# A change to a kernel

A Trainium2 kernel in Tile for eight cores. Each change is traced through the code before it is run; then its result is given, and at the end why.

## The inputs

From the reference program:

~~~python
kernel_name = 'mk_decoder_postln_d1_seqx_r8_eeaa58'
~~~

The reference program's inputs, by name, type and shape, before any split over the cores:

~~~text
x: bfloat16 [16, 128, 256]
ctx_2048: bfloat16 [16, 128, 256]
L0_attn_wq: bfloat16 [256, 256]
L0_attn_wk: bfloat16 [256, 256]
L0_attn_wv: bfloat16 [256, 256]
L0_attn_wo: bfloat16 [256, 256]
L0_attn_inv_freq: bfloat16 [8]
L0_xattn_time_decay: bfloat16 [256]
L0_xattn_time_first: bfloat16 [256]
L0_ffn_w1: bfloat16 [704, 256]
L0_ffn_w2: bfloat16 [704, 256]
L0_ffn_w3: bfloat16 [256, 704]
~~~

## The kernel

This version passes the check below.

~~~python
from concourse import mybir
from concourse.masks import make_identity
import concourse.bass as bass
F32 = mybir.dt.float32
BF = mybir.dt.bfloat16
FP16 = mybir.dt.float16
ALU = mybir.AluOpType
ACT = mybir.ActivationFunctionType
AX = mybir.AxisListType
GROUPS = [list(range(8))]
CORES = ("core_a", "core_b", "hbm")
NEG = -30000.0
RND = 1536.0
WN = 704.0 * 256.0
def input_shard_spec():
    return {
        "x": (CORES, None, None),
        "ctx_2048": (CORES, None, None),
        "L0_ffn_w1": (CORES, None),
        "L0_ffn_w2": (CORES, None),
        "L0_ffn_w3": (None, CORES),
    }
def kernel(tc, ins, outs):
    nc = tc.nc
    out = outs[0]
    V, S, G, T = nc.vector, nc.scalar, nc.gpsimd, nc.tensor
    from contextlib import ExitStack
    es = ExitStack()
    with es:
        cp = es.enter_context(tc.tile_pool(name="const", bufs=1))
        wp = es.enter_context(tc.tile_pool(name="work", bufs=2))
        pp_ = es.enter_context(tc.tile_pool(name="ps", bufs=2, space=bass.MemoryType.PSUM))
        def ps(shape, dt=F32, tag="ps", bufs=None):
            return pp_.tile(shape, dt, name=tag, tag=tag, bufs=bufs)
        S.preload_act_table_set("natural_log_exp_and_others")
        idf = cp.tile([128, 128], F32, name="idf")
        make_identity(nc, idf[:])
        idb = cp.tile([128, 128], BF, name="idb")
        V.tensor_copy(idb[:], idf[:])
        idh = cp.tile([128, 128], FP16, name="idh")
        V.tensor_copy(idh[:], idf[:])
        xs = cp.tile([128, 2, 256], BF, name="xs")
        wn = cp.tile([128, 4, 2, 256], BF, name="wn")
        cx = cp.tile([128, 2, 256], BF, name="cx")
        w12 = cp.tile([88, 2, 256], BF, name="w12")
        w3 = cp.tile([128, 2, 88], BF, name="w3")
        tdf = cp.tile([4, 128], BF, name="tdf")
        def wload(i, n):
            nc.sync.dma_start(out=wn[:, i], in_=ins["L0_attn_" + n].rearrange("(c p) f -> p c f", p=128))
        nc.sync.dma_start(out=xs[:], in_=ins["x"].rearrange("b t c -> t b c"))
        wload(0, "wq")
        wload(1, "wk")
        wload(2, "wv")
        nc.sync.dma_start(out=w12[:, 0], in_=ins["L0_ffn_w1"][:, :])
        nc.sync.dma_start(out=w12[:, 1], in_=ins["L0_ffn_w2"][:, :])
        nc.sync.dma_start(out=w3[:], in_=ins["L0_ffn_w3"].rearrange("(c p) f -> p c f", p=128))
        wload(3, "wo")
        nc.sync.dma_start(out=cx[:], in_=ins["ctx_2048"].rearrange("b t c -> t b c"))
        nc.sync.dma_start(out=tdf[0:2], in_=ins["L0_xattn_time_decay"].rearrange("(c p) -> c p", p=128))
        nc.sync.dma_start(out=tdf[2:4], in_=ins["L0_xattn_time_first"].rearrange("(c p) -> c p", p=128))
        part = cp.tile([128, 4], F32, name="part")
        G.memset(part[:], 0.0)
        ones = cp.tile([128, 128], F32, name="ones")
        G.memset(ones[:], 1.0)
        mhalf = cp.tile([128, 1], F32, name="mhalf")
        G.memset(mhalf[:], -0.5)
        eps = cp.tile([128, 1], F32, name="eps")
        G.memset(eps[:], 1e-5)
        wsend = cp.tile([128, 608], BF, name="wsend")
        G.memset(wsend[:, 352:608], 0.0)
        pm, EE, E1 = [], [], []
        for b in range(2):
            pm.append(cp.tile([128, 2, 129], F32, name=f"pm{b}"))
            EE.append(cp.tile([128, 4, 2, 130], FP16, name=f"EE{b}"))
            E1.append(cp.tile([128, 2, 2, 130], FP16, name=f"E1{b}"))
            G.memset(pm[b][:, :, 0:1], NEG)
            G.memset(EE[b][:, :, :, 0:2], 0.0)
            G.memset(E1[b][:, :, :, 0:2], 0.0)
        parts = cp.tile([128, 8, 4], F32, name="parts")
        wall = cp.tile([128, 8, 608], BF, name="wall")
        every = [cp.tile([128, 8, 256], BF, name=f"every{b}") for b in range(2)]
        mine = [cp.tile([128, 256], BF, name=f"mine{b}") for b in range(2)]
        cc = es.enter_context(tc.collective(
            replica_groups=GROUPS, shared_outs=[parts[:], wall[:], every[0][:], every[1][:]], sems=4))
        def gather(k, dst, src):
            inc = cc.remote_dma_broadcast_einops(dst, src, remote_sem=cc.sems[k], repeat="R p f -> S p R f")
            cc.wait_inc(cc.sems[k], inc, acquire=[dst])
        xT = cp.tile([128, 2, 2, 128], BF, name="xT")
        p = ps([128, 2, 2, 128], BF, "tp")
        for b in range(2):
            for c in range(2):
                T.transpose(p[:, b, c], xs[:, b, c * 128:(c + 1) * 128], idb[:])
        S.copy(xT[:], p[:])
        wT = cp.tile([128, 2, 1024], BF, name="wT")
        def wtrans(i):
            p = ps([128, 2, 2, 128], BF, "tp")
            for c in range(2):
                for oc in range(2):
                    T.transpose(p[:, c, oc], wn[:, i, oc, c * 128:(c + 1) * 128], idb[:])
            dst = wT[:, :, i * 256:(i + 1) * 256]
            if i == 2:
                V.tensor_copy(dst.rearrange("p c (d t) -> p c d t", d=16),
                              p[:].rearrange("p c o f -> p c (o f)").rearrange("p c (t d) -> p c d t", d=16))
            elif i == 1:
                V.tensor_copy(dst, p[:].rearrange("p c o f -> p c (o f)"))
            else:
                S.copy(dst, p[:].rearrange("p c o f -> p c (o f)"))
        for i in range(3):
            wtrans(i)
        wmean = cp.tile([128, 4], F32, name="wmean")
        wscale = cp.tile([128, 4], F32, name="wscale")
        wk = cp.tile([128, 4], F32, name="wk")
        vT = cp.tile([128, 2, 2, 128], FP16, name="vT")
        wdec = cp.tile([128, 2], F32, name="wdec")
        rows = cp.tile([4, 128], FP16, name="rows")
        def weight_sums():
            junk = cp.tile([128, 256], BF, name="junk")
            S.activation(junk[0:88, :], w12[:, 0], ACT.Abs, accum_out=part[0:88, 0:1])
            S.activation(junk[0:88, :], w12[:, 1], ACT.Abs, accum_out=part[0:88, 1:2])
            S.activation(junk[:, 0:176], w3[:].rearrange("p c f -> p (c f)"), ACT.Abs, accum_out=part[:, 2:3])
            gather(0, parts[:], part[:])
        def late_weights():
            wtrans(3)
            p = ps([128, 2, 2, 128], BF, "tp")
            for b in range(2):
                for c in range(2):
                    T.transpose(p[:, b, c], cx[:, b, c * 128:(c + 1) * 128], idb[:])
            S.copy(vT[:], p[:])
            p = ps([128, 4], BF, "tp")
            T.transpose(p[:], tdf[:], idb[0:4, 0:4])
            S.activation(wdec[:], p[:, 0:2], ACT.Exp)
            V.tensor_scalar(wdec[:], wdec[:], -1.0, None, ALU.mult)
            er = cp.tile([2, 128], F32, name="er")
            S.activation(er[:], tdf[0:2], ACT.Exp)
            V.tensor_copy(rows[:], tdf[:])
            V.tensor_scalar(rows[0:2], er[:], 60000.0, None, ALU.min)
        def ternarise():
            sp = ps([128, 8, 4], F32, "tp")
            T.matmul(sp[:].rearrange("p r f -> p (r f)"), lhsT=ones[:], rhs=parts[:].rearrange("p r f -> p (r f)"),
                     start=True, stop=True)
            V.tensor_reduce(wmean[:], sp[:].rearrange("p r f -> p f r"), axis=AX.X, op=ALU.add)
            V.tensor_scalar(wmean[:], wmean[:], 1.0 / WN, 1e-5, ALU.mult, ALU.max)
            V.reciprocal(wscale[:], wmean[:])
            V.tensor_scalar(wk[:], wmean[:], 1.0 / 127.0, None, ALU.mult)
            t12 = cp.tile([88, 2, 256], FP16, name="t12")
            t3 = cp.tile([128, 176], FP16, name="t3")
            for i in range(2):
                S.activation(t12[:, i], w12[:, i], ACT.Copy, scale=wscale[0:88, i:i + 1], bias=RND)
            S.activation(t3[:], w3[:].rearrange("p c f -> p (c f)"), ACT.Copy, scale=wscale[:, 2:3], bias=RND)
            V.tensor_scalar(t12[:], t12[:], RND - 1, RND + 1, ALU.max, ALU.min)
            V.tensor_scalar(t3[:], t3[:], RND - 1, RND + 1, ALU.max, ALU.min)
            p = ps([128, 4, 128], FP16, "tp")
            for i in range(2):
                for c in range(2):
                    T.transpose(p[:, 2 * i + c, 0:88], t12[:, i, c * 128:(c + 1) * 128], idh[0:88, 0:88])
            S.activation(wsend[:, 0:352].rearrange("p (a f) -> p a f", a=4), p[:, :, 0:88], ACT.Copy, bias=-RND)
            p = ps([88, 2, 128], FP16, "tp")
            for c in range(2):
                T.transpose(p[:, c], t3[:, c * 88:(c + 1) * 88], idh[:])
            S.activation(wsend[0:88, 352:608], p[:].rearrange("p c f -> p (c f)"), ACT.Copy, bias=-RND)
            gather(1, wall[:], wsend[:])
        def stats(z):
            st = wp.tile([128, 6], F32, name="st")
            V.bn_stats(st[:], z)
            mv = wp.tile([128, 2], F32, name="mv")
            V.bn_aggr(mv[:], st[:])
            return mv
        def norm_act(z, dst):
            mv = stats(z)
            rs = wp.tile([128, 1], F32, name="rs")
            S.activation(rs[:], mv[:, 1:2], ACT.Ln, bias=eps[:])
            S.activation(rs[:], rs[:], ACT.Exp, scale=-0.5)
            nb = wp.tile([128, 1], F32, name="nb")
            V.tensor_scalar(nb[:], mv[:, 0:1], rs[:], -1.0, ALU.mult, ALU.mult)
            S.activation(dst, z, ACT.Identity, scale=rs[:], bias=nb[:])
        def norm_pow(z, dst):
            mv = stats(z)
            rs = wp.tile([128, 1], F32, name="rs")
            V.tensor_scalar(mv[:, 1:2], mv[:, 1:2], 1e-5, None, ALU.add)
            G.tensor_tensor(rs[:], mv[:, 1:2], mhalf[:], ALU.pow)
            V.tensor_scalar(dst, z, mv[:, 0:1], rs[:], ALU.subtract, ALU.mult)
        def tile_stages(b):
            qk = ps([128, 512], F32, "big", 4)
            for c in range(2):
                T.matmul(qk[:], lhsT=xT[:, b, c], rhs=wT[:, c, 0:512], start=c == 0, stop=c == 1)
            qs = wp.tile([128, 512], FP16, name="qs")
            S.copy(qs[:], qk[:])
            vp = ps([128, 256], F32, "big", 4)
            for c in range(2):
                T.matmul(vp[:], lhsT=xT[:, b, c], rhs=wT[:, c, 512:768], start=c == 0, stop=c == 1)
            vs = wp.tile([128, 256], FP16, name="vs")
            S.copy(vs[:], vp[:])
            yield
            q4 = qs[:, 0:256].rearrange("p (h d) -> p h d", h=16).unsqueeze(2).to_broadcast([128, 16, 16, 16])
            k4 = qs[:, 256:512].rearrange("p (t d) -> p t d", t=16).unsqueeze(1).to_broadcast([128, 16, 16, 16])
            pr = wp.tile([128, 16, 16, 16], BF, name="pr")
            V.tensor_tensor(pr[:], q4, k4, ALU.mult)
            sps = ps([128, 16, 16], F32, "acc")
            for d in range(16):
                T.matmul(sps[:].rearrange("p h t -> p (h t)"), lhsT=idb[:],
                         rhs=pr[:, :, :, d].rearrange("p h t -> p (h t)"), start=d == 0, stop=d == 15)
            yield
            mx = wp.tile([128, 16], F32, name="mx")
            V.tensor_reduce(mx[:], sps[:], axis=AX.X, op=ALU.max)
            sd = wp.tile([128, 16, 16], F32, name="sd")
            V.tensor_tensor(sd[:], sps[:], mx[:].unsqueeze(2).to_broadcast([128, 16, 16]), ALU.subtract)
            ex = wp.tile([128, 16, 16], F32, name="ex")
            S.activation(ex[:], sd[:], ACT.Exp, scale=0.25)
            sm = wp.tile([128, 16], F32, name="sm")
            V.tensor_reduce(sm[:], ex[:], axis=AX.X, op=ALU.add)
            V.reciprocal(sm[:], sm[:])
            pb = wp.tile([128, 16, 16], FP16, name="pb")
            V.tensor_tensor(pb[:], ex[:], sm[:].unsqueeze(2).to_broadcast([128, 16, 16]), ALU.mult)
            yield
            pr2 = wp.tile([128, 16, 16, 16], FP16, name="pr2")
            V.tensor_tensor(pr2[:], pb[:].unsqueeze(2).to_broadcast([128, 16, 16, 16]),
                            vs[:].rearrange("p (d t) -> p d t", d=16).unsqueeze(1).to_broadcast([128, 16, 16, 16]),
                            ALU.mult)
            p2 = pr2[:].rearrange("p h d t -> p (h d) t")
            ap_ = ps([128, 2, 128], F32, "acc")
            for c in range(2):
                for t in range(16):
                    T.matmul(ap_[:, c], lhsT=p2[:, c * 128:(c + 1) * 128, t], rhs=idh[:], start=t == 0, stop=t == 15)
            aT = wp.tile([128, 2, 128], FP16, name="aT")
            S.copy(aT[:], ap_[:])
            z1 = ps([128, 256], F32, "acc")
            T.matmul(z1[:], lhsT=idb[:], rhs=xs[:, b], start=True, stop=False)
            for c in range(2):
                T.matmul(z1[:], lhsT=aT[:, c], rhs=wT[:, c, 768:1024], start=False, stop=c == 1)
            yield
            x1 = wp.tile([128, 256], FP16, name="x1")
            norm_act(z1[:], x1[:])
            yield
            kT = ps([128, 2, 128], F32, "tp")
            for c in range(2):
                T.matmul(kT[:, c], lhsT=x1[:, c * 128:(c + 1) * 128], rhs=idh[:], start=True, stop=True)
            kx = ps([128, 2, 2, 128], F32, "tp")
            for j in range(2):
                for c in range(2):
                    T.matmul(kx[:, j, c], lhsT=x1[:, c * 128:(c + 1) * 128], rhs=idh[:], start=True, stop=False)
                    T.matmul(kx[:, j, c], lhsT=rows[:], rhs=idh[0:4, 2 * j + c:2 * j + c + 1].to_broadcast([4, 128]),
                             start=False, stop=True)
            for c in range(2):
                V.tensor_tensor_scan(pm[b][:, c, 1:129], wdec[:, c:c + 1].to_broadcast([128, 128]), kT[:, c],
                                     NEG, ALU.add, ALU.max)
            yield
            xx = wp.tile([128, 2, 2, 128], FP16, name="xx")
            V.tensor_tensor(xx[:], kx[:], pm[b][:, :, 0:128].unsqueeze(1).to_broadcast([128, 2, 2, 128]), ALU.subtract)
            rr = wp.tile([128, 2, 2, 2, 128], FP16, name="rr")
            V.tensor_scalar(rr[:, 0], xx[:], 0.0, None, ALU.min)
            V.tensor_scalar(rr[:, 1], xx[:], 0.0, None, ALU.max)
            ee, e1 = EE[b], E1[b]
            ev = ee[:].rearrange("p (a s) c t -> p s a c t", s=2)
            for j in range(2):
                S.activation(ev[:, 1, j, :, 2:130], rr[:, 0, j], ACT.Exp)
                S.activation(e1[:, j, :, 2:130], rr[:, 1, j], ACT.Exp, scale=-1.0)
                V.tensor_tensor(ev[:, 0, j, :, 2:130], ev[:, 1, j, :, 2:130], vT[:, b], ALU.mult)
            yield
            ab = wp.tile([128, 2, 260], FP16, name="ab")
            fe = e1[:, 0].rearrange("p c t -> p (c t)")
            for j in (1, 0):
                V.tensor_tensor_scan(ab[:, j, 0:259], fe[:, 1:260], ee[:, j].rearrange("p c t -> p (c t)")[:, 1:260],
                                     0.0, ALU.mult, ALU.add)
            abv = ab[:].rearrange("p s (c t) -> p s c t", c=2)[:, :, :, 0:128]
            nd = wp.tile([128, 2, 2, 128], FP16, name="nd")
            for j in (1, 0):
                V.tensor_tensor(nd[:, j], abv[:, j], e1[:, 1, :, 2:130], ALU.mult)
                V.tensor_tensor(nd[:, j], nd[:, j], ee[:, 2 + j, :, 2:130], ALU.add)
            ld = wp.tile([128, 2, 128], F32, name="ld")
            S.activation(ld[:], nd[:, 1], ACT.Ln)
            rc = wp.tile([128, 2, 128], FP16, name="rc")
            S.activation(rc[:], ld[:], ACT.Exp, scale=-1.0)
            yT = wp.tile([128, 2, 128], FP16, name="yT")
            V.tensor_tensor(yT[:], nd[:, 0], rc[:], ALU.mult)
            z2 = ps([128, 256], F32, "acc")
            for c in range(2):
                cs = slice(c * 128, (c + 1) * 128)
                T.matmul(z2[:, cs], lhsT=idh[:], rhs=x1[:, cs], start=True, stop=False)
                T.matmul(z2[:, cs], lhsT=yT[:, c], rhs=idh[:], start=False, stop=True)
            yield
            x2 = wp.tile([128, 256], F32, name="x2")
            norm_act(z2[:], x2[:])
            if b == 1:
                S.preload_act_table_set("silu_and_others")
            yield
            am = wp.tile([128, 1], F32, name="am")
            V.tensor_reduce(am[:], x2[:], axis=AX.X, op=ALU.max, apply_absolute_value=True)
            inv = wp.tile([128, 1], F32, name="inv")
            V.tensor_scalar(inv[:], am[:], 1e-5, 1.0 / 127.0, ALU.max, ALU.mult)
            sc = wp.tile([128, 1], F32, name="sc")
            V.reciprocal(sc[:], inv[:])
            xq = wp.tile([128, 256], FP16, name="xq")
            V.tensor_scalar(xq[:], x2[:], sc[:], RND, ALU.mult, ALU.add)
            a12 = wp.tile([128, 2], F32, name="a12")
            V.tensor_tensor(a12[:], wmean[:, 0:2], inv[:].to_broadcast([128, 2]), ALU.mult)
            a2q = wp.tile([128, 1], F32, name="a2q")
            V.tensor_scalar(a2q[:], a12[:, 1:2], 127.0, None, ALU.mult)
            p = ps([128, 2, 128], FP16, "tp")
            for c in range(2):
                T.transpose(p[:, c], xq[:, c * 128:(c + 1) * 128], idh[:])
            xqT = wp.tile([128, 2, 128], BF, name="xqT")
            S.activation(xqT[:], p[:], ACT.Copy, bias=-RND)
            hp = [[ps([128, 4, 88], F32, "big", 4) for _ in range(2)] for _ in range(2)]
            for g in range(2):
                for i in range(2):
                    for c in range(2):
                        o = (2 * i + c) * 88
                        T.matmul(hp[i][g][:], lhsT=xqT[:, c], rhs=wall[:, 4 * g:4 * g + 4, o:o + 88],
                                 start=c == 0, stop=c == 1)
            yield
            sl = wp.tile([128, 2, 4, 88], F32, name="sl")
            gg = wp.tile([128, 2, 4, 88], F32, name="gg")
            for g in range(2):
                S.activation(sl[:, g], hp[0][g][:], ACT.Silu, scale=a12[:, 0:1])
                V.tensor_tensor(gg[:, g], sl[:, g], hp[1][g][:], ALU.mult)
            am2 = wp.tile([128, 1], F32, name="am2")
            V.tensor_reduce(am2[:], gg[:], axis=AX.XYZ, op=ALU.max, apply_absolute_value=True)
            inv2 = wp.tile([128, 1], F32, name="inv2")
            V.tensor_scalar(inv2[:], am2[:], a12[:, 1:2], 1e-5, ALU.mult, ALU.max)
            sg = wp.tile([128, 1], F32, name="sg")
            V.reciprocal(sg[:], inv2[:])
            V.tensor_tensor(sg[:], sg[:], a2q[:], ALU.mult)
            f3 = wp.tile([128, 1], F32, name="f3")
            V.tensor_tensor(f3[:], inv2[:], wk[:, 2:3], ALU.mult)
            hq = wp.tile([128, 2, 4, 88], FP16, name="hq")
            V.tensor_scalar(hq[:, 0], gg[:, 0], sg[:], RND, ALU.mult, ALU.add)
            S.activation(hq[:, 1], gg[:, 1], ACT.Copy, scale=sg[:], bias=RND)
            yield
            hT = wp.tile([88, 2, 4, 128], BF, name="hT")
            for g in range(2):
                p = ps([88, 4, 128], FP16, "tp")
                for r in range(4):
                    T.transpose(p[:, r], hq[:, g, r], idh[:])
                if g == 0:
                    V.tensor_scalar(hT[:, g], p[:], RND, None, ALU.subtract)
                else:
                    S.activation(hT[:, g], p[:], ACT.Copy, bias=-RND)
            yp = ps([128, 256], F32, "acc")
            for r in range(8):
                T.matmul(yp[:], lhsT=hT[:, r // 4, r % 4], rhs=wall[0:88, r, 352:608], start=r == 0, stop=r == 7)
            yield
            z3 = wp.tile([128, 256], F32, name="z3")
            V.scalar_tensor_tensor(z3[:], yp[:], f3[:], x2[:], ALU.mult, ALU.add)
            norm_pow(z3[:], mine[b][:])
            gather(2 + b, every[b][:], mine[b][:])
            nc.sync.dma_start(out=out.rearrange("(r b) t c -> b t r c", b=2)[b], in_=every[b][:])
            yield
        gens = [tile_stages(0), tile_stages(1)]
        plan = {1: weight_sums, 3: late_weights, 5: ternarise}
        step = 0
        done = [False, False]
        while not all(done):
            for b in range(2):
                if not done[b]:
                    try:
                        next(gens[b])
                    except StopIteration:
                        done[b] = True
                step += 1
                if step in plan:
                    plan[step]()
~~~

## The check

Each version is built for the chip and then run in the instruction-level simulator with its race detector on. The run must end, and the outputs must be finite and agree with the reference within bounds. A version can fail by a data race, a semaphore race, a deadlock, NaN or inf, wrong values, a read of memory that it has not written, or a refusal by the build. The simulator fills memory that was never written with NaN and refuses most reads of bytes that still belong to an earlier tile. Tile gives a tile its slot at its first write; tiles of one tag take their slots in the order in which the code first writes them, while other ready work may be reordered; a deadlock over slots is found when the kernel is built. The race detector takes semaphore waits and drains, with what follows from them, as order. Queue order serves between TensorE's matmuls and transposes, except in the row-tile case below; on another engine it does not order a compute instruction's write after an earlier compute instruction's read, whatever the distance. It also counts as data races, when nothing orders them, two engines on one PSUM bank and 32-partition quadrant, reads included; two matmuls from different row tiles of one tiling mode into one bank and quadrant; and two Pool instructions in which different Q7 cores both read or both write the same 16 partitions, the cores being counted from each operand's start partition. A wait on an engine's compute instruction covers its earlier compute instructions. Most reads of SBUF or PSUM bytes last written under another tensor's name are refused, padding included.

## Change 1, to the kernel above

~~~diff
--- before.py
+++ after.py
@@ -32,13 +32,7 @@
         pp_ = es.enter_context(tc.tile_pool(name="ps", bufs=2, space=bass.MemoryType.PSUM))
         def ps(shape, dt=F32, tag="ps", bufs=None):
             return pp_.tile(shape, dt, name=tag, tag=tag, bufs=bufs)
-        S.preload_act_table_set("natural_log_exp_and_others")
-        idf = cp.tile([128, 128], F32, name="idf")
-        make_identity(nc, idf[:])
-        idb = cp.tile([128, 128], BF, name="idb")
-        V.tensor_copy(idb[:], idf[:])
-        idh = cp.tile([128, 128], FP16, name="idh")
-        V.tensor_copy(idh[:], idf[:])
+        dt16 = lambda shape, name: cp.tile(shape, FP16, name=name)
         xs = cp.tile([128, 2, 256], BF, name="xs")
         wn = cp.tile([128, 4, 2, 256], BF, name="wn")
         cx = cp.tile([128, 2, 256], BF, name="cx")
@@ -55,17 +49,19 @@
         nc.sync.dma_start(out=w12[:, 1], in_=ins["L0_ffn_w2"][:, :])
         nc.sync.dma_start(out=w3[:], in_=ins["L0_ffn_w3"].rearrange("(c p) f -> p c f", p=128))
         wload(3, "wo")
-        nc.sync.dma_start(out=cx[:], in_=ins["ctx_2048"].rearrange("b t c -> t b c"))
         nc.sync.dma_start(out=tdf[0:2], in_=ins["L0_xattn_time_decay"].rearrange("(c p) -> c p", p=128))
         nc.sync.dma_start(out=tdf[2:4], in_=ins["L0_xattn_time_first"].rearrange("(c p) -> c p", p=128))
+        nc.sync.dma_start(out=cx[:], in_=ins["ctx_2048"].rearrange("b t c -> t b c"))
+        idb = cp.tile([128, 128], BF, name="idb")
+        make_identity(nc, idb[:])
+        idh = cp.tile([128, 128], FP16, name="idh")
+        make_identity(nc, idh[:])
         part = cp.tile([128, 4], F32, name="part")
         G.memset(part[:], 0.0)
         ones = cp.tile([128, 128], F32, name="ones")
         G.memset(ones[:], 1.0)
         mhalf = cp.tile([128, 1], F32, name="mhalf")
         G.memset(mhalf[:], -0.5)
-        eps = cp.tile([128, 1], F32, name="eps")
-        G.memset(eps[:], 1e-5)
         wsend = cp.tile([128, 608], BF, name="wsend")
         G.memset(wsend[:, 352:608], 0.0)
         pm, EE, E1 = [], [], []
@@ -82,31 +78,31 @@
         mine = [cp.tile([128, 256], BF, name=f"mine{b}") for b in range(2)]
         cc = es.enter_context(tc.collective(
             replica_groups=GROUPS, shared_outs=[parts[:], wall[:], every[0][:], every[1][:]], sems=4))
+        es.enter_context(tc.manual_schedule(engines={V.engine, S.engine, T.engine}))
+        S.preload_act_table_set("natural_log_exp_and_others")
         def gather(k, dst, src):
             inc = cc.remote_dma_broadcast_einops(dst, src, remote_sem=cc.sems[k], repeat="R p f -> S p R f")
             cc.wait_inc(cc.sems[k], inc, acquire=[dst])
         xT = cp.tile([128, 2, 2, 128], BF, name="xT")
-        p = ps([128, 2, 2, 128], BF, "tp")
-        for b in range(2):
-            for c in range(2):
-                T.transpose(p[:, b, c], xs[:, b, c * 128:(c + 1) * 128], idb[:])
-        S.copy(xT[:], p[:])
         wT = cp.tile([128, 2, 1024], BF, name="wT")
-        def wtrans(i):
-            p = ps([128, 2, 2, 128], BF, "tp")
+        def wtrans(i, tag, bufs, eng):
+            p = ps([128, 2, 2, 128], BF, tag, bufs)
             for c in range(2):
                 for oc in range(2):
                     T.transpose(p[:, c, oc], wn[:, i, oc, c * 128:(c + 1) * 128], idb[:])
             dst = wT[:, :, i * 256:(i + 1) * 256]
+            src = p[:].rearrange("p c o f -> p c (o f)")
             if i == 2:
-                V.tensor_copy(dst.rearrange("p c (d t) -> p c d t", d=16),
-                              p[:].rearrange("p c o f -> p c (o f)").rearrange("p c (t d) -> p c d t", d=16))
-            elif i == 1:
-                V.tensor_copy(dst, p[:].rearrange("p c o f -> p c (o f)"))
-            else:
-                S.copy(dst, p[:].rearrange("p c o f -> p c (o f)"))
-        for i in range(3):
-            wtrans(i)
+                dst = dst.rearrange("p c (d t) -> p c d t", d=16)
+                src = src.rearrange("p c (t d) -> p c d t", d=16)
+            (S.copy if eng is S else V.tensor_copy)(dst, src)
+        p = ps([128, 2, 2, 128], BF, "big", 4)
+        for b in range(2):
+            for c in range(2):
+                T.transpose(p[:, b, c], xs[:, b, c * 128:(c + 1) * 128], idb[:])
+        S.copy(xT[:], p[:])
+        wtrans(0, "big", 4, V)
+        wtrans(1, "big", 4, S)
         wmean = cp.tile([128, 4], F32, name="wmean")
         wscale = cp.tile([128, 4], F32, name="wscale")
         wk = cp.tile([128, 4], F32, name="wk")
@@ -120,41 +116,42 @@
             S.activation(junk[:, 0:176], w3[:].rearrange("p c f -> p (c f)"), ACT.Abs, accum_out=part[:, 2:3])
             gather(0, parts[:], part[:])
         def late_weights():
-            wtrans(3)
-            p = ps([128, 2, 2, 128], BF, "tp")
+            wtrans(3, "tp1", 1, S)
+            p = ps([128, 2, 2, 128], BF, "tp0", 1)
             for b in range(2):
                 for c in range(2):
                     T.transpose(p[:, b, c], cx[:, b, c * 128:(c + 1) * 128], idb[:])
             S.copy(vT[:], p[:])
-            p = ps([128, 4], BF, "tp")
+            p = ps([128, 4], BF, "tp1", 1)
             T.transpose(p[:], tdf[:], idb[0:4, 0:4])
             S.activation(wdec[:], p[:, 0:2], ACT.Exp)
-            V.tensor_scalar(wdec[:], wdec[:], -1.0, None, ALU.mult)
+            G.tensor_scalar(wdec[:], wdec[:], -1.0, None, ALU.mult)
             er = cp.tile([2, 128], F32, name="er")
             S.activation(er[:], tdf[0:2], ACT.Exp)
-            V.tensor_copy(rows[:], tdf[:])
-            V.tensor_scalar(rows[0:2], er[:], 60000.0, None, ALU.min)
+            G.tensor_copy(rows[:], tdf[:])
+            G.tensor_scalar(rows[0:2], er[:], 60000.0, None, ALU.min)
         def ternarise():
-            sp = ps([128, 8, 4], F32, "tp")
+            sp = ps([128, 8, 4], F32, "tp1", 1)
             T.matmul(sp[:].rearrange("p r f -> p (r f)"), lhsT=ones[:], rhs=parts[:].rearrange("p r f -> p (r f)"),
                      start=True, stop=True)
             V.tensor_reduce(wmean[:], sp[:].rearrange("p r f -> p f r"), axis=AX.X, op=ALU.add)
             V.tensor_scalar(wmean[:], wmean[:], 1.0 / WN, 1e-5, ALU.mult, ALU.max)
             V.reciprocal(wscale[:], wmean[:])
-            V.tensor_scalar(wk[:], wmean[:], 1.0 / 127.0, None, ALU.mult)
+            G.tensor_scalar(wk[:], wmean[:], 1.0 / 127.0, None, ALU.mult)
             t12 = cp.tile([88, 2, 256], FP16, name="t12")
             t3 = cp.tile([128, 176], FP16, name="t3")
             for i in range(2):
                 S.activation(t12[:, i], w12[:, i], ACT.Copy, scale=wscale[0:88, i:i + 1], bias=RND)
             S.activation(t3[:], w3[:].rearrange("p c f -> p (c f)"), ACT.Copy, scale=wscale[:, 2:3], bias=RND)
-            V.tensor_scalar(t12[:], t12[:], RND - 1, RND + 1, ALU.max, ALU.min)
-            V.tensor_scalar(t3[:], t3[:], RND - 1, RND + 1, ALU.max, ALU.min)
-            p = ps([128, 4, 128], FP16, "tp")
+            G.tensor_scalar(t12[:], t12[:], RND - 1, RND + 1, ALU.max, ALU.min)
+            G.tensor_scalar(t3[:], t3[:], RND - 1, RND + 1, ALU.max, ALU.min)
+            yield
+            p = ps([128, 4, 128], FP16, "tp1", 1)
             for i in range(2):
                 for c in range(2):
                     T.transpose(p[:, 2 * i + c, 0:88], t12[:, i, c * 128:(c + 1) * 128], idh[0:88, 0:88])
             S.activation(wsend[:, 0:352].rearrange("p (a f) -> p a f", a=4), p[:, :, 0:88], ACT.Copy, bias=-RND)
-            p = ps([88, 2, 128], FP16, "tp")
+            p = ps([88, 2, 128], FP16, "tp0", 1)
             for c in range(2):
                 T.transpose(p[:, c], t3[:, c * 88:(c + 1) * 88], idh[:])
             S.activation(wsend[0:88, 352:608], p[:].rearrange("p c f -> p (c f)"), ACT.Copy, bias=-RND)
@@ -164,86 +161,92 @@
             V.bn_stats(st[:], z)
             mv = wp.tile([128, 2], F32, name="mv")
             V.bn_aggr(mv[:], st[:])
-            return mv
+            rs = wp.tile([128, 2], F32, name="rs")
+            G.tensor_scalar(rs[:, 1:2], mv[:, 1:2], 1e-5, None, ALU.add)
+            G.tensor_tensor(rs[:, 0:1], rs[:, 1:2], mhalf[:], ALU.pow)
+            return mv, rs
         def norm_act(z, dst):
-            mv = stats(z)
-            rs = wp.tile([128, 1], F32, name="rs")
-            S.activation(rs[:], mv[:, 1:2], ACT.Ln, bias=eps[:])
-            S.activation(rs[:], rs[:], ACT.Exp, scale=-0.5)
+            mv, rs = stats(z)
             nb = wp.tile([128, 1], F32, name="nb")
-            V.tensor_scalar(nb[:], mv[:, 0:1], rs[:], -1.0, ALU.mult, ALU.mult)
-            S.activation(dst, z, ACT.Identity, scale=rs[:], bias=nb[:])
-        def norm_pow(z, dst):
-            mv = stats(z)
-            rs = wp.tile([128, 1], F32, name="rs")
-            V.tensor_scalar(mv[:, 1:2], mv[:, 1:2], 1e-5, None, ALU.add)
-            G.tensor_tensor(rs[:], mv[:, 1:2], mhalf[:], ALU.pow)
-            V.tensor_scalar(dst, z, mv[:, 0:1], rs[:], ALU.subtract, ALU.mult)
+            G.scalar_tensor_tensor(nb[:], mv[:, 0:1], -1.0, rs[:, 0:1], ALU.mult, ALU.mult)
+            yield 'n'
+            S.activation(dst, z, ACT.Identity, scale=rs[:, 0:1], bias=nb[:])
+        def norm_dve(z, dst):
+            mv, rs = stats(z)
+            V.tensor_scalar(dst, z, mv[:, 0:1], rs[:, 0:1], ALU.subtract, ALU.mult)
+        DQ = [(0, 4, V), (4, 8, V), (8, 12, V), (12, 16, G)]
+        acc = lambda b, shape: ps(shape, F32, f"acc{b}", 1)
         def tile_stages(b):
             qk = ps([128, 512], F32, "big", 4)
             for c in range(2):
                 T.matmul(qk[:], lhsT=xT[:, b, c], rhs=wT[:, c, 0:512], start=c == 0, stop=c == 1)
             qs = wp.tile([128, 512], FP16, name="qs")
-            S.copy(qs[:], qk[:])
+            S.copy(qs[:, 0:256], qk[:, 0:256])
+            V.tensor_copy(qs[:, 256:512], qk[:, 256:512])
+            yield 'qk'
             vp = ps([128, 256], F32, "big", 4)
             for c in range(2):
                 T.matmul(vp[:], lhsT=xT[:, b, c], rhs=wT[:, c, 512:768], start=c == 0, stop=c == 1)
             vs = wp.tile([128, 256], FP16, name="vs")
             S.copy(vs[:], vp[:])
-            yield
+            yield 'v'
             q4 = qs[:, 0:256].rearrange("p (h d) -> p h d", h=16).unsqueeze(2).to_broadcast([128, 16, 16, 16])
             k4 = qs[:, 256:512].rearrange("p (t d) -> p t d", t=16).unsqueeze(1).to_broadcast([128, 16, 16, 16])
-            pr = wp.tile([128, 16, 16, 16], BF, name="pr")
-            V.tensor_tensor(pr[:], q4, k4, ALU.mult)
-            sps = ps([128, 16, 16], F32, "acc")
+            pr = wp.tile([128, 4, 16, 16, 4], BF, name="pr")
+            for i, (a, z, eng) in enumerate(DQ):
+                eng.tensor_tensor(pr[:, i], q4[:, :, :, a:z], k4[:, :, :, a:z], ALU.mult)
+            yield 'm1'
+            sps = acc(b, [128, 16, 16])
             for d in range(16):
                 T.matmul(sps[:].rearrange("p h t -> p (h t)"), lhsT=idb[:],
-                         rhs=pr[:, :, :, d].rearrange("p h t -> p (h t)"), start=d == 0, stop=d == 15)
-            yield
+                         rhs=pr[:, d // 4, :, :, d % 4].rearrange("p h t -> p (h t)"), start=d == 0, stop=d == 15)
+            yield 'm1pe'
             mx = wp.tile([128, 16], F32, name="mx")
             V.tensor_reduce(mx[:], sps[:], axis=AX.X, op=ALU.max)
             sd = wp.tile([128, 16, 16], F32, name="sd")
             V.tensor_tensor(sd[:], sps[:], mx[:].unsqueeze(2).to_broadcast([128, 16, 16]), ALU.subtract)
             ex = wp.tile([128, 16, 16], F32, name="ex")
             S.activation(ex[:], sd[:], ACT.Exp, scale=0.25)
+            yield 'sm'
             sm = wp.tile([128, 16], F32, name="sm")
             V.tensor_reduce(sm[:], ex[:], axis=AX.X, op=ALU.add)
             V.reciprocal(sm[:], sm[:])
             pb = wp.tile([128, 16, 16], FP16, name="pb")
             V.tensor_tensor(pb[:], ex[:], sm[:].unsqueeze(2).to_broadcast([128, 16, 16]), ALU.mult)
-            yield
-            pr2 = wp.tile([128, 16, 16, 16], FP16, name="pr2")
-            V.tensor_tensor(pr2[:], pb[:].unsqueeze(2).to_broadcast([128, 16, 16, 16]),
-                            vs[:].rearrange("p (d t) -> p d t", d=16).unsqueeze(1).to_broadcast([128, 16, 16, 16]),
-                            ALU.mult)
-            p2 = pr2[:].rearrange("p h d t -> p (h d) t")
-            ap_ = ps([128, 2, 128], F32, "acc")
-            for c in range(2):
-                for t in range(16):
-                    T.matmul(ap_[:, c], lhsT=p2[:, c * 128:(c + 1) * 128, t], rhs=idh[:], start=t == 0, stop=t == 15)
+            pr2 = wp.tile([128, 4, 16, 16, 4], FP16, name="pr2")
+            for i, (a, z, eng) in enumerate(DQ):
+                eng.tensor_tensor(pr2[:, i], pb[:, :, a:z].unsqueeze(2).to_broadcast([128, 16, 16, 4]),
+                                  vs[:].rearrange("p (d t) -> p d t", d=16)[:, :, a:z].unsqueeze(1).to_broadcast([128, 16, 16, 4]),
+                                  ALU.mult)
+            yield 'm2'
+            ap_ = [ps([128, 128], F32, f"acc{b}", 1), ps([128, 128], F32, f"tp{b}", 1)]
+            for t in range(16):
+                p2 = pr2[:, t // 4].rearrange("p h d t -> p (h d) t")
+                for c in range(2):
+                    T.matmul(ap_[c][:], lhsT=p2[:, c * 128:(c + 1) * 128, t % 4], rhs=idh[:], start=t == 0, stop=t == 15)
             aT = wp.tile([128, 2, 128], FP16, name="aT")
-            S.copy(aT[:], ap_[:])
-            z1 = ps([128, 256], F32, "acc")
+            for c in range(2):
+                S.copy(aT[:, c], ap_[c][:])
+            z1 = acc(b, [128, 256])
             T.matmul(z1[:], lhsT=idb[:], rhs=xs[:, b], start=True, stop=False)
             for c in range(2):
                 T.matmul(z1[:], lhsT=aT[:, c], rhs=wT[:, c, 768:1024], start=False, stop=c == 1)
-            yield
+            yield 'm2pe'
             x1 = wp.tile([128, 256], FP16, name="x1")
-            norm_act(z1[:], x1[:])
-            yield
-            kT = ps([128, 2, 128], F32, "tp")
+            yield from norm_act(z1[:], x1[:])
+            kT = acc(b, [128, 2, 128])
             for c in range(2):
                 T.matmul(kT[:, c], lhsT=x1[:, c * 128:(c + 1) * 128], rhs=idh[:], start=True, stop=True)
-            kx = ps([128, 2, 2, 128], F32, "tp")
+            kx = ps([128, 2, 2, 128], F32, f"tp{b}", 1)
             for j in range(2):
                 for c in range(2):
                     T.matmul(kx[:, j, c], lhsT=x1[:, c * 128:(c + 1) * 128], rhs=idh[:], start=True, stop=False)
                     T.matmul(kx[:, j, c], lhsT=rows[:], rhs=idh[0:4, 2 * j + c:2 * j + c + 1].to_broadcast([4, 128]),
                              start=False, stop=True)
+            yield 'x1'
             for c in range(2):
                 V.tensor_tensor_scan(pm[b][:, c, 1:129], wdec[:, c:c + 1].to_broadcast([128, 128]), kT[:, c],
                                      NEG, ALU.add, ALU.max)
-            yield
             xx = wp.tile([128, 2, 2, 128], FP16, name="xx")
             V.tensor_tensor(xx[:], kx[:], pm[b][:, :, 0:128].unsqueeze(1).to_broadcast([128, 2, 2, 128]), ALU.subtract)
             rr = wp.tile([128, 2, 2, 2, 128], FP16, name="rr")
@@ -251,11 +254,11 @@
             V.tensor_scalar(rr[:, 1], xx[:], 0.0, None, ALU.max)
             ee, e1 = EE[b], E1[b]
             ev = ee[:].rearrange("p (a s) c t -> p s a c t", s=2)
-            for j in range(2):
-                S.activation(ev[:, 1, j, :, 2:130], rr[:, 0, j], ACT.Exp)
-                S.activation(e1[:, j, :, 2:130], rr[:, 1, j], ACT.Exp, scale=-1.0)
-                V.tensor_tensor(ev[:, 0, j, :, 2:130], ev[:, 1, j, :, 2:130], vT[:, b], ALU.mult)
-            yield
+            S.activation(ev[:, 1, :, :, 2:130], rr[:, 0], ACT.Exp)
+            S.activation(e1[:, :, :, 2:130], rr[:, 1], ACT.Exp, scale=-1.0)
+            yield 'xx'
+            V.tensor_tensor(ev[:, 0, :, :, 2:130], ev[:, 1, :, :, 2:130],
+                            vT[:, b].unsqueeze(1).to_broadcast([128, 2, 2, 128]), ALU.mult)
             ab = wp.tile([128, 2, 260], FP16, name="ab")
             fe = e1[:, 0].rearrange("p c t -> p (c t)")
             for j in (1, 0):
@@ -263,26 +266,26 @@
                                      0.0, ALU.mult, ALU.add)
             abv = ab[:].rearrange("p s (c t) -> p s c t", c=2)[:, :, :, 0:128]
             nd = wp.tile([128, 2, 2, 128], FP16, name="nd")
-            for j in (1, 0):
-                V.tensor_tensor(nd[:, j], abv[:, j], e1[:, 1, :, 2:130], ALU.mult)
-                V.tensor_tensor(nd[:, j], nd[:, j], ee[:, 2 + j, :, 2:130], ALU.add)
+            V.tensor_tensor(nd[:], abv, e1[:, 1, :, 2:130].unsqueeze(1).to_broadcast([128, 2, 2, 128]), ALU.mult)
+            V.tensor_tensor(nd[:], nd[:], ee[:, 2:4, :, 2:130], ALU.add)
             ld = wp.tile([128, 2, 128], F32, name="ld")
             S.activation(ld[:], nd[:, 1], ACT.Ln)
             rc = wp.tile([128, 2, 128], FP16, name="rc")
             S.activation(rc[:], ld[:], ACT.Exp, scale=-1.0)
+            if b == 1:
+                S.preload_act_table_set("silu_and_others")
+            yield 'scan'
             yT = wp.tile([128, 2, 128], FP16, name="yT")
             V.tensor_tensor(yT[:], nd[:, 0], rc[:], ALU.mult)
-            z2 = ps([128, 256], F32, "acc")
+            z2 = acc(b, [128, 256])
             for c in range(2):
                 cs = slice(c * 128, (c + 1) * 128)
                 T.matmul(z2[:, cs], lhsT=idh[:], rhs=x1[:, cs], start=True, stop=False)
                 T.matmul(z2[:, cs], lhsT=yT[:, c], rhs=idh[:], start=False, stop=True)
-            yield
+            yield 'y'
             x2 = wp.tile([128, 256], F32, name="x2")
-            norm_act(z2[:], x2[:])
-            if b == 1:
-                S.preload_act_table_set("silu_and_others")
-            yield
+            yield from norm_act(z2[:], x2[:])
+            yield 'x2'
             am = wp.tile([128, 1], F32, name="am")
             V.tensor_reduce(am[:], x2[:], axis=AX.X, op=ALU.max, apply_absolute_value=True)
             inv = wp.tile([128, 1], F32, name="inv")
@@ -292,10 +295,10 @@
             xq = wp.tile([128, 256], FP16, name="xq")
             V.tensor_scalar(xq[:], x2[:], sc[:], RND, ALU.mult, ALU.add)
             a12 = wp.tile([128, 2], F32, name="a12")
-            V.tensor_tensor(a12[:], wmean[:, 0:2], inv[:].to_broadcast([128, 2]), ALU.mult)
+            G.tensor_tensor(a12[:], wmean[:, 0:2], inv[:].to_broadcast([128, 2]), ALU.mult)
             a2q = wp.tile([128, 1], F32, name="a2q")
-            V.tensor_scalar(a2q[:], a12[:, 1:2], 127.0, None, ALU.mult)
-            p = ps([128, 2, 128], FP16, "tp")
+            G.tensor_scalar(a2q[:], a12[:, 1:2], 127.0, None, ALU.mult)
+            p = ps([128, 2, 128], FP16, f"tp{b}", 1)
             for c in range(2):
                 T.transpose(p[:, c], xq[:, c * 128:(c + 1) * 128], idh[:])
             xqT = wp.tile([128, 2, 128], BF, name="xqT")
@@ -305,14 +308,15 @@
                 for i in range(2):
                     for c in range(2):
                         o = (2 * i + c) * 88
-                        T.matmul(hp[i][g][:], lhsT=xqT[:, c], rhs=wall[:, 4 * g:4 * g + 4, o:o + 88],
+                        T.matmul(hp[g][i][:], lhsT=xqT[:, c], rhs=wall[:, 4 * g:4 * g + 4, o:o + 88],
                                  start=c == 0, stop=c == 1)
-            yield
+            yield 'mm1'
             sl = wp.tile([128, 2, 4, 88], F32, name="sl")
             gg = wp.tile([128, 2, 4, 88], F32, name="gg")
             for g in range(2):
-                S.activation(sl[:, g], hp[0][g][:], ACT.Silu, scale=a12[:, 0:1])
-                V.tensor_tensor(gg[:, g], sl[:, g], hp[1][g][:], ALU.mult)
+                S.activation(sl[:, g], hp[g][0][:], ACT.Silu, scale=a12[:, 0:1])
+                V.tensor_tensor(gg[:, g], sl[:, g], hp[g][1][:], ALU.mult)
+            yield 'gg'
             am2 = wp.tile([128, 1], F32, name="am2")
             V.tensor_reduce(am2[:], gg[:], axis=AX.XYZ, op=ALU.max, apply_absolute_value=True)
             inv2 = wp.tile([128, 1], F32, name="inv2")
@@ -321,41 +325,41 @@
             V.reciprocal(sg[:], inv2[:])
             V.tensor_tensor(sg[:], sg[:], a2q[:], ALU.mult)
             f3 = wp.tile([128, 1], F32, name="f3")
-            V.tensor_tensor(f3[:], inv2[:], wk[:, 2:3], ALU.mult)
+            G.tensor_tensor(f3[:], inv2[:], wk[:, 2:3], ALU.mult)
             hq = wp.tile([128, 2, 4, 88], FP16, name="hq")
             V.tensor_scalar(hq[:, 0], gg[:, 0], sg[:], RND, ALU.mult, ALU.add)
             S.activation(hq[:, 1], gg[:, 1], ACT.Copy, scale=sg[:], bias=RND)
-            yield
+            yield 'hq'
             hT = wp.tile([88, 2, 4, 128], BF, name="hT")
+            p = ps([88, 2, 4, 128], FP16, f"tp{b}", 1)
             for g in range(2):
-                p = ps([88, 4, 128], FP16, "tp")
                 for r in range(4):
-                    T.transpose(p[:, r], hq[:, g, r], idh[:])
-                if g == 0:
-                    V.tensor_scalar(hT[:, g], p[:], RND, None, ALU.subtract)
-                else:
-                    S.activation(hT[:, g], p[:], ACT.Copy, bias=-RND)
-            yp = ps([128, 256], F32, "acc")
+                    T.transpose(p[:, g, r], hq[:, g, r], idh[:])
+                S.activation(hT[:, g], p[:, g], ACT.Copy, bias=-RND)
+            yp = acc(b, [128, 256])
             for r in range(8):
                 T.matmul(yp[:], lhsT=hT[:, r // 4, r % 4], rhs=wall[0:88, r, 352:608], start=r == 0, stop=r == 7)
-            yield
+            yield 'mm2'
             z3 = wp.tile([128, 256], F32, name="z3")
             V.scalar_tensor_tensor(z3[:], yp[:], f3[:], x2[:], ALU.mult, ALU.add)
-            norm_pow(z3[:], mine[b][:])
+            norm_dve(z3[:], mine[b][:])
             gather(2 + b, every[b][:], mine[b][:])
             nc.sync.dma_start(out=out.rearrange("(r b) t c -> b t r c", b=2)[b], in_=every[b][:])
-            yield
+            yield 'out'
         gens = [tile_stages(0), tile_stages(1)]
-        plan = {1: weight_sums, 3: late_weights, 5: ternarise}
-        step = 0
-        done = [False, False]
-        while not all(done):
-            for b in range(2):
-                if not done[b]:
-                    try:
-                        next(gens[b])
-                    except StopIteration:
-                        done[b] = True
-                step += 1
-                if step in plan:
-                    plan[step]()
+        tern = ternarise()
+        def run(order):
+            for s in order.split():
+                if s == "wv":
+                    wtrans(2, "big", 4, V)
+                elif s == "sums":
+                    weight_sums()
+                elif s == "late":
+                    late_weights()
+                elif s == "tern":
+                    next(tern, None)
+                else:
+                    got = next(gens[int(s[0])])
+                    assert got == s[1:], (got, s)
+        run("0qk wv 1qk 0v 0m1 1v 1m1 0m1pe 1m1pe sums 0sm 0m2 late 1sm 1m2 0m2pe tern 0n 1m2pe 0x1 tern 0xx 1n 1x1 0scan 1xx"
+            " 0y 0n 1scan 0x2 0mm1 1y 1n 1x2 1mm1 0gg 0hq 1gg 0mm2 1hq 0out 1mm2 1out")
~~~

### Trace

1. Hunks in order.
- Setup: `idf` and the early preload go; an unused `dt16` lambda arrives.
- Loads: the `cx` load moves last; `make_identity` writes `idb` (BF) and `idh` (FP16) directly; `eps` goes.
- Before the helpers: `tc.manual_schedule(engines={V.engine, S.engine, T.engine})`, then the preload. `wtrans` takes a tag, bufs and an engine; the x, wq, wk and wv transposes use "big".
- `late_weights`, `ternarise`: tags "tp0"/"tp1" with one buffer; several ops go to G; `ternarise` becomes a generator.
- Norms: `rs` is [128,2], with eps and pow on G; `norm_act` yields 'n'.
- Tile stages: `pr`/`pr2` are split in four, G taking the last; tags `acc{b}` and `tp{b}`; `ap_` is two tiles; exp, mult and `nd` ops are merged; `hp` is indexed [g][i]; one `p` serves `hT`.
- Driver: an explicit order string replaces `plan`.

2. PSUM space. "big" has 4 buffers; acc0, acc1, tp0 and tp1 have 1 each: 8 banks, exactly the 8 there are. Largest tiles: `kx` [2,2,128] F32 = 2048 B, `p` [88,2,4,128] FP16 = 2048 B, `qk` 512×4 = 2048 B. Each fits a bank. The old tags "tp" and "acc" have no users left. Every call with one tag passes the same bufs. It fits.

3. Order string against the yields. Tile 0 yields qk, v, m1, m1pe, sm, m2, m2pe, n, x1, xx, scan, y, n, x2, mm1, gg, hq, mm2, out. The tokens with prefix 0 read 0qk 0v 0m1 0m1pe 0sm 0m2 0m2pe 0n 0x1 0xx 0scan 0y 0n 0x2 0mm1 0gg 0hq 0mm2 0out: the same. Those with prefix 1 match too. The first `next(tern, None)` stops at the bare yield, the second ends the generator. The assert holds.

4. "big" slots. Creation order: x(0), wq(1), wk(2), qk0(3), wv(0), qk1(1), vp0(2), vp1(3), then four `hp` of tile 0 and four of tile 1. wv needs x read by `S.copy(xT[:], p[:])`, which is earlier on S; qk1 needs wq's V copy, vp0 needs wk's S copy, vp1 needs both reads of qk0; all are earlier. Can tile 1's `hp` hang? "1mm1" comes before "0gg", so T stands at tile 1's `hp` writes until S and V read tile 0's. S reaches the Silu of 0gg after 1mm1's `xqT` activation, whose input is the transposes T issues before those `hp` matmuls. V reaches 0gg after `xq`. Nothing in 0gg needs the blocked T matmuls: tile 0's were written in 0mm1. T is released. The next T work, 0mm2, needs `hq`, which also comes from S and V. No cycle.

5. "tp0" and "tp1". tp0: cx, ap_[1] of tile 0, kx0, t3, xq0, hT0. tp1: wo, tdf, sp, ap_[1] of tile 1, t12, kx1, xq1, hT1. The suspect place is the second "tern": its t3 transposes take tp0 while kx0 is read only in the later "0xx". T blocks there, and so does S at the second `wsend` activation. V has no work in this half of `ternarise`; its next instructions are the scans over `kT` and then `xx`, which need `kT`, `kx`, `wdec` and `pm`, all written by earlier T, S or G work or, for most of `pm`, by the scans themselves. `xx` finishes, kx0 is released, T and S resume, and S then runs the Exp ops of 0xx. No cycle. On tp1, t12 waits for `S.copy(aT[:, c], ap_[c][:])` of 1m2pe, earlier on S; kx1 follows `wsend`'s read.

6. "acc{b}": sps, ap_[0], z1, kT, z2, yp. Readers in order: V in sm, S `aT`, S `x1`, V scan in xx, S `x2`. Each precedes the next tile's first write in the string. z1's first matmul waits on the `aT[:, 0]` copy, which waits on earlier matmuls only.

7. "work" slots, two each. Most names are taken once per tile. `st`, `mv`, `rs` and `nb` are taken for 0n, 1n, 0n, 1n, and all but `nb` again in 0out and 1out. The third `rs` needs the first read by the `x1` activation in 0x1, which precedes the second 0n; the fifth needs 0x2, before 0out. It closes.

8. Two engines on one bank. `S.copy(qs[:, 0:256], qk[:, 0:256])` and `V.tensor_copy(qs[:, 256:512], qk[:, 256:512])` read one bank. The Trainium skill's PSUM page counts even read against read as a collision. Both accesses are to one tile, and Tile's bank tracker orders any two engines on one bank of one tensor; fixing the queue order does not remove that dependency. `hT`: transposes for g=1 follow S's read of g=0 in the same bank, also one tile, so ordered, and S's read depends only on g=0. In gg, S reads `hp[g][0]` and V `hp[g][1]`: separate banks. `z1` is read by V and then S, chained through `rs` and `nb`.

9. Accumulation. `ap_[0]` and `ap_[1]` are open together across t, but in different banks, so one `start` cannot clear the other's bits. Groups in `kT`, `kx` and `z2` open and close one after another on disjoint columns. Transposes of 88 or 4 narrow elements have even counts.

10. G operands. All new G ops read and write SBUF: `wdec`, `rows`, `wk`, `t12`, `t3`, `rs`, `nb`, `a12`, `a2q`, `f3`, `pr[:, 3]`, `pr2[:, 3]`. No PSUM tile appears. Every operand starts at partition 0, so core k always serves the same 16 partitions, and no two cores meet on one group. The Trainium skill warns that consecutive Pool instructions are no barrier between cores; the pair writing `rs[:, 1:2]` then reading it stays on each core's own partitions, and Tile tracks it. `rows[0:2]` is overwritten after the copy on the same core and tracked likewise. `scalar_tensor_tensor` on G takes (mv·−1)·rs, all F32; the Trainium skill does not say that GpSimd lacks it, nor that it has it. Some doubt stays there.

11. Indices of the split products. `pr[:, i]` is [128,16,16,4] from d in a:z; matmul d reads `pr[:, d // 4, :, :, d % 4]`: d=0 gives (0,0), d=7 gives (1,3), d=15 gives (3,3). h stride 64 and t stride 4 merge. `pr2` splits t the same way, `pb[:, :, a:z]` against `vs` [d,t] sliced on t; t=9 gives block 2, element 1, which is right. All 16 are written before the matmuls.

12. Merged ops. `ev[:, 1]` covers ee slots 1 and 3 and takes `rr[:, 0]` as [j,c,t]; `ev[:, 0]` covers 0 and 2 with `vT[:, b]` broadcast over j. `nd` takes `abv` [s,c,t], whose columns 0..127 and 130..257 lie within the 259 the scan writes; `ee[:, 2:4]` matches 2+j. `hp[g][i]` is written in creation order and read as [g][0], [g][1].

13. Activation tables. Silu's set is preloaded in 1scan; the last Exp and Ln on S are in that stage, and 0scan is earlier. The norms no longer use Ln or Exp: (var + 1e-5)^−0.5 is taken on G. Later S work is Identity, Copy and Silu.

14. Gathers and removed names. `eps` and `idf` have no reader left. `idb` and `idh` are written in full by G before T uses them. The four gathers keep their own semaphore and destination; each send needs only earlier work and the program is the same on all cores, so every core sends k before it needs k. T waits for `parts` in `sp` and for `wall` in 0mm1, both after the send in program order.

15. Weighing. No fault was found. The riskiest new access is the t3 transposes taking tp0 while kx0 is still unread; `V.tensor_tensor(xx[:], kx[:], ...)` frees it without needing the blocked T or S. Residual doubt lies with a builder refusal of a G op. The forecast is a pass.

Verdict before the run: it passes the check (chance of passing: 86 in 100).

### Result

The version was refused by the build.

~~~text
ValueError: I-381: Engine Pool is invalid for TensorScalarPtr instruction. Must be DVE. A scalar_tensor_tensor runs only on the Vector engine (DVE), and the compiler refuses the program. Use nc.vector.scalar_tensor_tensor
~~~

## Trying a fix

Step 10 left this open: it doubted `scalar_tensor_tensor` on G. I-381 names that form as TensorScalarPtr on Pool, valid only on DVE; the sole such call is `nb` in `norm_act`. A multiply by `rs` and one by -1.0, in forms G already uses, keep `nb` off V.

~~~diff
--- before.py
+++ after.py
@@ -169,5 +169,6 @@
             mv, rs = stats(z)
             nb = wp.tile([128, 1], F32, name="nb")
-            G.scalar_tensor_tensor(nb[:], mv[:, 0:1], -1.0, rs[:, 0:1], ALU.mult, ALU.mult)
+            G.tensor_tensor(nb[:], mv[:, 0:1], rs[:, 0:1], ALU.mult)
+            G.tensor_scalar(nb[:], nb[:], -1.0, None, ALU.mult)
             yield 'n'
             S.activation(dst, z, ACT.Identity, scale=rs[:, 0:1], bias=nb[:])
~~~

No scalar_tensor_tensor remains on Pool; the other call, for `z3`, is on V. The product is the same, since a change of sign is exact. Tile orders the second G instruction after the first, both start at partition 0, and `nb` keeps its two slots. The refusal may have hidden a later fault in the manual order, above all where the t3 transposes wait for kx0 in "tp0", but that order closes on recounting. Chance of passing: 80 in 100.

The patched version passed the check.

The pass confirms that the two instructions on G are accepted and that outputs stay within the check's bounds; the patched version was not run on a chip. The patch cures the fault. The bias is still computed on Pool, so the move off V is kept. What it gives up is the fused form: each `norm_act` issues one more Pool instruction, the second waiting for the first through `nb`. The `z3` line on V needs no mending.

## Why change 1 failed

The deciding rule is the message's own: a `scalar_tensor_tensor` is allowed only on the Vector engine, whatever the values, shapes and memory of its operands. Before the change the bias was a `V.tensor_scalar`, and the one `scalar_tensor_tensor`, which writes `z3`, was issued on `V`, where it stays. The build refused the failing version, so no program came of it that a chip could run.

The trace in hindsight. Step 10 reached the deciding line and left it open: "Some doubt stays there." It tested the new Pool operands for memory and partitions, but had nothing to show that the fused form may be issued on `G`. Step 15 carried the doubt as a residue, named a builder refusal of a G op, and ranked the t3 transposes' wait on tp0 as the riskiest access. The build met the residue first.

The printed code offered a hint: the passing kernel issues its one `scalar_tensor_tensor` on `V`, and the only Pool compute that its own lines issue on `G`, apart from memsets, is a `tensor_tensor`. The flat rule that Pool cannot take the form is in the message, not in the code.

The patched version keeps the tags, the order string and the split products, and it passed. Steps 3 and 5, on the order string and on tp0 and tp1, hold in that run, as far as the check covers them.

To carry over. When a change moves an operation from Vector to Pool, check that the instruction form itself is allowed there, besides its operands: `scalar_tensor_tensor` is refused on Pool, while the patched version's `tensor_scalar` with an immediate and its `tensor_tensor` were accepted.
